# A change to a kernel

A Trainium2 kernel in raw Bass. Each change is traced through the code before it is run; then its result is given, and at the end why.

## The inputs

The reference program's inputs, by name, type and shape:

~~~text
dense_ctx: float32 [2048, 16]
ids: int32 [2048, 39]
tbl_0: float32 [125000, 64]
tbl_1: float32 [1000, 64]
tbl_2: float32 [1250, 64]
tbl_3: float32 [1000, 64]
tbl_4: float32 [125000, 64]
tbl_5: float32 [125000, 64]
tbl_6: float32 [1250, 64]
tbl_7: float32 [12500, 64]
tbl_8: float32 [12500, 64]
tbl_9: float32 [12500, 64]
tbl_10: float32 [1000, 64]
tbl_11: float32 [1250, 64]
tbl_12: float32 [1000, 64]
tbl_13: float32 [12500, 64]
tbl_14: float32 [12500, 64]
tbl_15: float32 [1250, 64]
tbl_16: float32 [1000, 64]
tbl_17: float32 [12500, 64]
tbl_18: float32 [1250, 64]
tbl_19: float32 [1000, 64]
tbl_20: float32 [1000, 64]
tbl_21: float32 [1000, 64]
tbl_22: float32 [1250, 64]
tbl_23: float32 [1000, 64]
tbl_24: float32 [1000, 64]
tbl_25: float32 [12500, 64]
tbl_26: float32 [1250, 64]
tbl_27: float32 [1000, 64]
tbl_28: float32 [1000, 64]
tbl_29: float32 [1000, 64]
tbl_30: float32 [1000, 64]
tbl_31: float32 [1000, 64]
tbl_32: float32 [1000, 64]
tbl_33: float32 [1000, 64]
tbl_34: float32 [1250, 64]
tbl_35: float32 [12500, 64]
tbl_36: float32 [1000, 64]
tbl_37: float32 [1000, 64]
tbl_38: float32 [1000, 64]
W_top1: float32 [757, 512]
b_top1: float32 [512]
W_top2: float32 [512, 256]
b_top2: float32 [256]
W_top3: float32 [256, 1]
~~~

## The kernel

This version passes the check below.

~~~python
from contextlib import ExitStack
import concourse.bass as bass
from concourse import mybir
ALU = mybir.AluOpType
ACT = mybir.ActivationFunctionType
AX = mybir.AxisListType
F32 = mybir.dt.float32
BF16 = mybir.dt.bfloat16
F32R = mybir.dt.float32r
I32 = mybir.dt.int32
FIRST = 0
P = 128
BATCH = 2048
CHUNK = 512
CHUNKS = BATCH // CHUNK
TILES = CHUNK // P
DIM = 64
FIELDS = 39
DENSE = 16
VOCAB = [125000, 1000, 1250, 1000, 125000, 125000, 1250, 12500, 12500, 12500, 1000, 1250, 1000, 12500, 12500,
         1250, 1000, 12500, 1250, 1000, 1000, 1000, 1250, 1000, 1000, 12500, 1250, 1000, 1000, 1000, 1000,
         1000, 1000, 1000, 1250, 12500, 1000, 1000, 1000]
SHELVES = 125
SPLIT = 112
W8, W10, WMID = 8, 10, 100
F8 = [f for f in range(FIELDS) if VOCAB[f] == SHELVES * W8]
F10 = [f for f in range(FIELDS) if VOCAB[f] == SHELVES * W10]
EARLY = F8 + F10
LARGE = [f for f in range(FIELDS) if VOCAB[f] > SHELVES * WMID]
MIDDLE = [f for f in range(FIELDS) if VOCAB[f] == SHELVES * WMID]
NMID = 2
LATE = LARGE + MIDDLE
ORDER = EARLY + LATE
NE, NL = len(EARLY), len(LATE)
NFETCH = NL - NMID
NHOT = NE + NMID
LANE = 32
PER_GROUP = P // LANE
GROUPS = NE // PER_GROUP
GROUP_W = [W8 if ORDER[g * PER_GROUP] in F8 else W10 for g in range(GROUPS)]
G8 = GROUP_W.count(W8)
BATCHES = [(0, 3), (3, G8), (G8, GROUPS)]
PARTS = 3
RE, RL = PARTS * NE, PARTS * NL
PIECE = 25
PIECES = WMID // PIECE
STAGES = 4
PAIRS = FIELDS * (FIELDS - 1) // 2
EARLY_PAIRS = NE * (NE - 1) // 2
KCH = 6
KROWS = [P, P, EARLY_PAIRS - 2 * P, P, P, PAIRS - EARLY_PAIRS + DENSE - 2 * P]
H1, H2 = 512, 256
M1, M2 = H1 // P, H2 // P
ROUND = 12582912.0
QR_ROWS = CHUNKS * NHOT
C_PART, C_J8, C_J10, C_INV, C_OFF, C_NEGW = range(6)
O_SUM = 0
O_E1 = O_SUM + GROUPS * RE
O_E2 = O_E1 + KCH * P
O_L1 = O_E2 + 3 * P
O_L2 = O_L1 + P
O_ID = O_L2 + 3 * P
O_SLOT = O_ID + P
NCONST = O_SLOT + WMID
MID_TILES = min(TILES, CHUNK // (NMID * WMID))
MID_STEPS = {1: [0], 2: [0, 2], 4: [0, 2, 4, 6]}[TILES // MID_TILES]
GROUP_STEPS = [7, 9, 11, 13, 15, 17, 19]
SUM_STEPS = GROUP_STEPS[1:] + [21]
ROW_STEPS = {2: 2, 3: 3}
NEXT_ROW_STEPS = {0: 15, 1: 23}
PIECE_STEPS = [12, 15, 18, 20, 22]
ZRING = 3
def build_tower(nc, ids_rows, ids_cols, dense_t, tab8, tab10, late_tables, w1, w2, columns, fconst, bconst, out):
    assert EARLY_PAIRS <= 3 * P and sum(KROWS) == w1.shape[0] and QR_ROWS <= P
    with ExitStack() as ctx:
        def sb(name, shape, dt):
            return ctx.enter_context(nc.sbuf_tensor(name, shape, dt))
        def ps(name):
            return ctx.enter_context(nc.psum_tensor(name, [P, CHUNK], F32))
        def sem(name):
            return ctx.enter_context(nc.semaphore(name))
        shelf_dram = nc.dram_tensor("shelf_scratch", (CHUNKS, NHOT, CHUNK), BF16, kind="Internal").ap()
        slot_dram = nc.dram_tensor("slot_scratch", (CHUNKS, NHOT, CHUNK), BF16, kind="Internal").ap()
        fc = sb("fc", [P, 6], F32)
        bc = sb("bc", [P, NCONST], BF16)
        shelf_h = sb("shelf_h", [QR_ROWS, CHUNK], BF16)
        slot_h = sb("slot_h", [QR_ROWS, CHUNK], BF16)
        idc = sb("idc", [P, CHUNKS * TILES * NL], I32)
        idx = sb("idx", [P, TILES, NL], I32)
        mid_shelf = sb("mid_shelf", [P, CHUNKS * TILES, NMID], F32)
        mid_slot = sb("mid_slot", [P, CHUNKS * TILES * NMID], F32)
        stage = sb("stage", [P, STAGES, PER_GROUP * W10 * DIM], F32)
        tsum = sb("tsum", [P, NE, W10], F32)
        trest = sb("trest", [P, NE, W10], F32)
        tparts = sb("tparts", [P, NE, LANE], BF16)
        msum = sb("msum", [P, NMID, WMID], F32)
        mrest = sb("mrest", [P, NMID, WMID], F32)
        mparts = sb("mparts", [P, NMID, PARTS, WMID], BF16)
        shelf_b = sb("shelf_b", [P, NHOT, CHUNK], BF16)
        slot_b = sb("slot_b", [P, GROUPS, CHUNK], BF16)
        onehot = sb("onehot", [P, NHOT, CHUNK], BF16)
        picked = sb("picked", [P, GROUPS, CHUNK], BF16)
        mid_picked = sb("mid_picked", [P, MID_TILES * NMID, WMID], F32)
        rows = sb("rows", [P, TILES, NL, DIM], F32)
        rsum = sb("rsum", [P, TILES, NL], F32)
        rrest = sb("rrest", [P, 2, TILES, NL], F32)
        rparts = sb("rparts", [P, TILES, PARTS, NL], BF16)
        s_early = sb("s_early", [RE, CHUNK], BF16)
        s_late = sb("s_late", [RL, CHUNK], BF16)
        factor = sb("factor", [P, CHUNK], F32)
        z = sb("z", [P, CHUNK], F32)
        idr = factor[0:QR_ROWS, :].bitcast(I32)
        shelf_f = z[0:QR_ROWS, :]
        z_hi = sb("z_hi", [P, ZRING, CHUNK], F32R)
        z_lo = sb("z_lo", [P, ZRING, CHUNK], F32R)
        dense = sb("dense", [DENSE, CHUNK], F32)
        w1_hi = sb("w1_hi", [P, KCH, H1], F32R)
        w1_lo = sb("w1_lo", [P, KCH, H1], F32R)
        w2_sb = sb("w2_sb", [P, M1, H2], F32)
        cols = sb("cols", [P, 2 * M2 + M1], F32)
        w3_sb, b1_sb, b2_sb = cols[:, 0:M2], cols[:, M2:M2 + M1], cols[:, M2 + M1:]
        hidden = sb("hidden", [P, M1 + M2, CHUNK], F32)
        w1_raw = hidden
        h1, h2 = hidden[:, 0:M1, :], hidden[:, M1:, :]
        y_sb = sb("y_sb", [1, CHUNK], F32)
        look = ps("look")
        early = ps("early")
        pa = ps("pa")
        pb = ps("pb")
        ph = [ps(f"ph{m}") for m in range(M1)]
        FIRST_BANKS = [look, ph[3]]
        SPREAD_BANKS = ph[0:3]
        sum_w = bc[:, O_SUM:O_E1].rearrange("p (g s) -> p g s", g=GROUPS)
        ident = bc[:, O_ID:O_ID + P]
        slots = bc[:, O_SLOT:NCONST]
        ids_in = sem("ids_in")
        consts_in = sem("consts_in")
        bconst_in = sem("bconst_in")
        idc_in = sem("idc_in")
        dense_in = sem("dense_in")
        w1_in = sem("w1_in")
        w2_in = sem("w2_in")
        w1_rounded = sem("w1_rounded")
        w1_split = sem("w1_split")
        stage_in = [sem(f"stage_in{i}") for i in range(STAGES)]
        stage_summed = sem("stage_summed")
        shelf_calc = sem("shelf_calc")
        shelf_spread = sem("shelf_spread")
        shelf_copied = sem("shelf_copied")
        shelf_ready = sem("shelf_ready")
        slot_ready = sem("slot_ready")
        mid_calc = sem("mid_calc")
        scratch_shelf = sem("scratch_shelf")
        scratch_slot = sem("scratch_slot")
        shelf_in = [sem(f"shelf_in{g}") for g in range(GROUPS + 1)]
        slot_in = [sem(f"slot_in{n}") for n in range(PER_GROUP)]
        zeroed = sem("zeroed")
        table_split = sem("table_split")
        tparts_ready = sem("tparts_ready")
        mid_split = sem("mid_split")
        mparts_ready = sem("mparts_ready")
        onehot_ready = sem("onehot_ready")
        mid_onehot_ready = sem("mid_onehot_ready")
        looked_up = sem("looked_up")
        picked_ready = sem("picked_ready")
        mid_looked_up = sem("mid_looked_up")
        mid_ready = sem("mid_ready")
        idx_ready = sem("idx_ready")
        rows_in = [sem(f"rows_in{t}") for t in range(TILES)]
        rows_summed = [sem(f"rows_summed{t}") for t in range(TILES)]
        row_split = sem("row_split")
        rparts_ready = sem("rparts_ready")
        early_acc = sem("early_acc")
        early_ready = sem("early_ready")
        late_acc = sem("late_acc")
        late_ready = sem("late_ready")
        selected = sem("selected")
        factor_ready = sem("factor_ready")
        z_product = sem("z_product")
        dense_placed = sem("dense_placed")
        z_hi_ready = sem("z_hi_ready")
        z_lo_ready = sem("z_lo_ready")
        h1_acc = sem("h1_acc")
        h1_ready = sem("h1_ready")
        h2_acc = sem("h2_acc")
        h2_ready = sem("h2_ready")
        y_acc = sem("y_acc")
        y_ready = sem("y_ready")
        y_out = sem("y_out")
        block = ctx.enter_context(nc.Block())
        @block.sync
        def _(sp):
            sp.dma_start(idr[:, :], ids_rows).then_inc(ids_in, 16)
            sp.dma_start(fc[:, :], fconst).then_inc(consts_in, 16)
            def to_stage(use, n, src):
                if use >= STAGES:
                    sp.wait_ge(stage_summed, use - STAGES + 1)
                for a, b in ((0, SPLIT), (SPLIT, SHELVES)):
                    sp.dma_start(stage[a:b, use % STAGES, 0:n], src[a:b, :]).then_inc(stage_in[use % STAGES], 16)
            def load_group(g):
                n = PER_GROUP * GROUP_W[g] * DIM
                to_stage(g, n, tab8[:, g * n:(g + 1) * n] if g < G8 else tab10[:, (g - G8) * n:(g - G8 + 1) * n])
            def load_shelves(c, first, last):
                for g in range(first, last):
                    a, b = g * PER_GROUP, min((g + 1) * PER_GROUP, NHOT)
                    sp.dma_start(shelf_b[:, a:b, :],
                                 shelf_dram[bass.ds(c, 1), a:b, :].rearrange("c f n -> c (f n)").partition_broadcast(P)
                                 ).then_inc(shelf_in[g], 16)
            def load_slots(c):
                for lane in range(PER_GROUP):
                    sp.dma_start(slot_b[lane * LANE:(lane + 1) * LANE, :, :],
                                 slot_dram[bass.ds(c, 1), 0:NE, :].rearrange("c (g l) n -> l c g n", l=PER_GROUP)[lane]
                                 .partition_broadcast(LANE)).then_inc(slot_in[lane], 16)
            load_group(0)
            load_group(1)
            sp.wait_ge(slot_ready, 1)
            sp.dma_start(slot_dram.rearrange("c f n -> (c f) n"), slot_h[:, :]).then_inc(scratch_slot, 16)
            load_group(2)
            sp.dma_start(shelf_dram.rearrange("c f n -> (c f) n"), shelf_h[:, :]).then_inc(scratch_shelf, 16)
            sp.wait_ge(scratch_slot, 16)
            load_slots(0)
            for g in range(3, GROUPS):
                load_group(g)
            a = 0
            for k in range(KCH):
                for r0, r1 in ((0, SPLIT), (SPLIT, KROWS[k])):
                    sp.dma_start(w1_raw[r0:r1, k, :], w1[a + r0:a + r1, :]).then_inc(w1_in, 16)
                a += KROWS[k]
            sp.dma_start(w2_sb[:, :, :], w2.rearrange("(k p) n -> p k n", p=P)).then_inc(w2_in, 16)
            sp.wait_ge(scratch_shelf, 16)
            sp.wait_ge(onehot_ready, GROUPS)
            load_shelves(1, 0, 3)
            sp.wait_ge(picked_ready, GROUPS)
            load_slots(1)
            sp.wait_ge(rows_in[TILES - 1], 16 * NL)
            load_shelves(1, 3, GROUPS + 1)
            for i in range(NMID):
                for q in range(PIECES):
                    src = late_tables[NFETCH + i].rearrange("(q r) d -> q (r d)", q=SHELVES)
                    to_stage(GROUPS + i * PIECES + q, PIECE * DIM, src[:, q * PIECE * DIM:(q + 1) * PIECE * DIM])
            with sp.Fori(2, CHUNKS) as c:
                sp.wait_ge(onehot_ready, c * GROUPS)
                load_shelves(c, 0, GROUPS)
                sp.wait_ge(mid_onehot_ready, c - 1)
                load_shelves(c, GROUPS, GROUPS + 1)
                sp.wait_ge(picked_ready, c * GROUPS)
                load_slots(c)
        @block.gpsimd
        def _(pool):
            pool.dma_start(idc[:, :], ids_cols).then_inc(idc_in, 16)
            pool.wait_ge(idc_in, 16)
            def fetch(c, t, fields):
                pool.tensor_copy(idx[:, t, 0:fields], idc[:, bass.ds((c * TILES + t) * NL, fields)]
                                 ).then_inc(idx_ready, 1)
                pool.wait_ge(idx_ready, c * TILES + t + 1)
                pool.nop(nofuse=True)
                for k in range(fields):
                    pool.indirect_dma_start(rows[:, t, k, :], None, late_tables[k],
                                            bass.IndirectOffsetOnAxis(ap=idx[:, t, k:k + 1], axis=0)
                                            ).then_inc(rows_in[t], 16)
            for t in range(TILES):
                fetch(0, t, NL)
            with pool.Fori(1, CHUNKS) as c:
                for t in range(TILES):
                    pool.wait_ge(rows_summed[t], c)
                    fetch(c, t, NFETCH)
        def rows_landed(c, first):
            return 16 * NL if first else 16 * NL + 16 * NFETCH * c
        @block.vector
        def _(dve):
            dve.wait_ge(ids_in, 16)
            dve.wait_ge(consts_in, 16)
            dve.tensor_scalar(shelf_f[:, :], idr[:, :], fc[0:QR_ROWS, C_INV:C_INV + 1],
                              fc[0:QR_ROWS, C_OFF:C_OFF + 1], ALU.mult, ALU.add).then_inc(shelf_calc, 1)
            dve.wait_ge(shelf_calc, 1)
            dve.tensor_scalar(shelf_h[:, :], shelf_f[:, :], ROUND, ROUND, ALU.add,
                              ALU.subtract).then_inc(shelf_ready, 1)
            dve.wait_ge(shelf_ready, 1)
            dve.scalar_tensor_tensor(out=slot_h[:, :], in0=shelf_h[:, :], scalar=fc[0:QR_ROWS, C_NEGW:C_NEGW + 1],
                                     in1=idr[:, :], op0=ALU.mult, op1=ALU.add).then_inc(slot_ready, 1)
            dve.memset(tparts[:, :, :], 0.0).then_inc(zeroed, 1)
            dve.wait_ge(idc_in, 16)
            mid_ids = idc[:, :].rearrange("p (t k) -> p t k", k=NL)[:, :, NFETCH:NL]
            dve.tensor_scalar(mid_shelf[:, :, :], mid_ids, 1.0 / WMID, 0.5 / WMID - 0.5, ALU.mult,
                              ALU.add).then_inc(mid_calc, 1)
            dve.wait_ge(mid_calc, 1)
            dve.tensor_scalar(mid_shelf[:, :, :], mid_shelf[:, :, :], ROUND, ROUND, ALU.add,
                              ALU.subtract).then_inc(mid_calc, 1)
            dve.wait_ge(mid_calc, 2)
            dve.scalar_tensor_tensor(out=mid_slot[:, :].rearrange("p (t k) -> p t k", k=NMID),
                                     in0=mid_shelf[:, :, :], scalar=-float(WMID), in1=mid_ids, op0=ALU.mult,
                                     op1=ALU.add).then_inc(mid_calc, 1)
            def split(value, rest, part, calc, base, done):
                dve.tensor_copy(part(0), value).then_inc(calc, 1)
                dve.wait_ge(calc, base + 1)
                dve.tensor_tensor(rest(0), value, part(0), ALU.subtract).then_inc(calc, 1)
                dve.wait_ge(calc, base + 2)
                dve.tensor_copy(part(1), rest(0)).then_inc(calc, 1)
                dve.wait_ge(calc, base + 3)
                dve.tensor_tensor(rest(1), rest(0), part(1), ALU.subtract).then_inc(calc, 1)
                dve.wait_ge(calc, base + 4)
                dve.tensor_copy(part(2), rest(1)).then_inc(done, 1)
            def sum_stage(use, n, o):
                dve.wait_ge(stage_in[use % STAGES], 32 * (use // STAGES + 1))
                dve.tensor_reduce(o, stage[0:SHELVES, use % STAGES, 0:n * DIM].rearrange("p (r d) -> p r d", d=DIM),
                                  AX.X, ALU.add).then_inc(stage_summed, 1)
            def onehots(c, g):
                a, b = g * PER_GROUP, min((g + 1) * PER_GROUP, NHOT)
                if c is FIRST:
                    dve.wait_ge(shelf_copied, b)
                else:
                    dve.wait_ge(shelf_in[g], 16 * c)
                dve.tensor_scalar(onehot[0:SHELVES, a:b, :], shelf_b[0:SHELVES, a:b, :],
                                  fc[0:SHELVES, C_PART:C_PART + 1], None, ALU.is_equal
                                  ).then_inc(onehot_ready if g < GROUPS else mid_onehot_ready, 1)
            def pick(c, g, bank):
                if g == 0:
                    for lane in range(PER_GROUP):
                        dve.wait_ge(slot_in[lane], 16 * (c + 1))
                dve.wait_ge(looked_up, c * GROUPS + g + 1)
                j = C_J8 if GROUP_W[g] == W8 else C_J10
                dve.scalar_tensor_tensor(out=picked[:, g, :], in0=slot_b[:, g, :], scalar=fc[:, j:j + 1],
                                         in1=bank[:, :], op0=ALU.is_equal, op1=ALU.mult).then_inc(picked_ready, 1)
            def pick_middle(c, r):
                dve.wait_ge(mid_looked_up, (c - 1) * (TILES // MID_TILES) + r + 1)
                if r == 0:
                    dve.wait_ge(mid_calc, 3)
                else:
                    dve.wait_ge(mid_ready, ((c - 1) * TILES + r * MID_TILES) * NMID)
                for n in range(MID_TILES):
                    t = r * MID_TILES + n
                    for i in range(NMID):
                        at = n * NMID + i
                        dve.scalar_tensor_tensor(out=mid_picked[:, at, :], in0=slots,
                                                 scalar=mid_slot[:, bass.ds((c * TILES + t) * NMID + i, 1)],
                                                 in1=look[:, at * WMID:(at + 1) * WMID], op0=ALU.is_equal,
                                                 op1=ALU.mult, accum_out=rsum[:, t, NFETCH + i:NFETCH + i + 1]
                                                 ).then_inc(mid_ready, 1)
            def sum_rows(c, t, first):
                n = NL if first else NFETCH
                dve.wait_ge(rows_in[t], rows_landed(c, first))
                dve.tensor_reduce(rsum[:, t, 0:n], rows[:, t, 0:n, :], AX.X, ALU.add).then_inc(rows_summed[t], 1)
            def split_rows(c, first):
                for t in range(TILES):
                    dve.wait_ge(rows_summed[t], c + 1)
                if not first:
                    dve.wait_ge(mid_ready, c * TILES * NMID)
                split(rsum[:, :, :], lambda i: rrest[:, i, :, :], lambda i: rparts[:, :, i, :], row_split, 4 * c,
                      rparts_ready)
            def multiply(c, k):
                if not (k == 0 and c is FIRST):
                    dve.wait_ge(z_lo_ready, c * KCH + k)
                dve.wait_ge(factor_ready, c * KCH + k + 1)
                dve.tensor_tensor(z[0:KROWS[k], :], factor[0:KROWS[k], :], pb[0:KROWS[k], :],
                                  ALU.mult).then_inc(z_product, 1)
            def remainder(c, k):
                dve.wait_ge(z_hi_ready, c * KCH + k + 1)
                dve.tensor_tensor(z_lo[0:KROWS[k], k % ZRING, :], z[0:KROWS[k], :],
                                  z_hi[0:KROWS[k], k % ZRING, :].bitcast(F32), ALU.subtract).then_inc(z_lo_ready, 1)
            for n, (a, b) in enumerate(BATCHES):
                w = GROUP_W[a]
                for g in range(a, b):
                    sum_stage(g, PER_GROUP * w, tsum[0:SHELVES, g * PER_GROUP:(g + 1) * PER_GROUP, 0:w])
                    if n == 0:
                        onehots(FIRST, g)
                    if g == a and n == 1:
                        for later in range(b - 2, GROUPS):
                            onehots(FIRST, later)
                    if g == a and n > 0:
                        for done in range(*BATCHES[n - 1]):
                            pick(0, done, FIRST_BANKS[done % 2])
                dve.wait_ge(stage_summed, b)
                if n == 0:
                    dve.wait_ge(zeroed, 1)
                fa, fb = a * PER_GROUP, b * PER_GROUP
                split(tsum[0:SHELVES, fa:fb, 0:w], lambda i: (trest, tsum)[i][0:SHELVES, fa:fb, 0:w],
                      lambda i: tparts[0:SHELVES, fa:fb, i * w:(i + 1) * w], table_split, 4 * n, tparts_ready)
            for g in range(*BATCHES[-1]):
                pick(0, g, FIRST_BANKS[g % 2])
            def split_w1(k):
                dve.wait_ge(w1_rounded, k + 1)
                dve.tensor_tensor(w1_lo[0:KROWS[k], k, :], w1_raw[0:KROWS[k], k, :],
                                  w1_hi[0:KROWS[k], k, :].bitcast(F32), ALU.subtract).then_inc(w1_split, 1)
            split_w1(0)
            sum_rows(0, 0, True)
            multiply(FIRST, 0)
            split_w1(1)
            remainder(0, 0)
            sum_rows(0, 1, True)
            multiply(0, 1)
            split_w1(2)
            remainder(0, 1)
            def sum_middle(n):
                i, q = divmod(n, PIECES)
                sum_stage(GROUPS + n, PIECE, msum[0:SHELVES, i, q * PIECE:(q + 1) * PIECE])
                if q == PIECES - 1:
                    dve.wait_ge(stage_summed, GROUPS + n + 1)
                    split(msum[0:SHELVES, i, :], lambda n: (mrest, msum)[n][0:SHELVES, i, :],
                          lambda n: mparts[0:SHELVES, i, n, :], mid_split, 4 * i, mparts_ready)
            def step(c, first=False, last=False):
                if not first:
                    for g in range(0, 0 if last else 3):
                        onehots(c + 1, g)
                    multiply(c, 0)
                    for g in range(3, 3 if last else 4):
                        onehots(c + 1, g)
                    remainder(c, 0)
                    for g in range(4, 4 if last else 6):
                        onehots(c + 1, g)
                    multiply(c, 1)
                    for g in range(6, 6 if last else 7):
                        onehots(c + 1, g)
                    remainder(c, 1)
                for k in range(KCH):
                    if first and k >= 1 and k + 2 < KCH:
                        split_w1(k + 2)
                    for m in range(M1):
                        at = k * M1 + m
                        if not last:
                            if at == 4 and first:
                                onehots(c + 1, 0)
                            if at in GROUP_STEPS:
                                g = GROUP_STEPS.index(at)
                                if g + 1 < GROUPS and first:
                                    onehots(c + 1, g + 1)
                                pick(c + 1, g, look)
                            if at == 18:
                                onehots(c + 1, GROUPS)
                        if m == {1: 1}.get(k, 1) and 0 < k < KCH - 1:
                            remainder(c, k + 1)
                        for t in ROW_STEPS:
                            if at == ROW_STEPS[t]:
                                sum_rows(c, t, first)
                        for t in NEXT_ROW_STEPS:
                            if at == NEXT_ROW_STEPS[t] and not last:
                                sum_rows(c + 1, t, False)
                        if at in MID_STEPS and not first:
                            pick_middle(c, MID_STEPS.index(at))
                        if at == 3:
                            split_rows(c, first)
                        if first and at in PIECE_STEPS:
                            sum_middle(PIECE_STEPS.index(at))
                    if k < 4:
                        multiply(c, k + 2)
                for n in range(len(PIECE_STEPS), NMID * PIECES if first else 0):
                    sum_middle(n)
            step(0, first=True)
            with dve.Fori(1, CHUNKS - 1) as c:
                step(c)
            step(CHUNKS - 1, last=True)
        @block.scalar
        def _(act):
            act.dma_start(bc[:, :], bconst).then_inc(bconst_in, 16)
            act.dma_start(dense[:, :], dense_t[:, 0:CHUNK]).then_inc(dense_in, 16)
            act.dma_start(cols[:, :], columns).then_inc(w2_in, 16)
            for f in range(NE):
                act.wait_ge(shelf_spread, f + 1)
                act.copy(shelf_b[:, f, :], SPREAD_BANKS[f % 3][:, :]).then_inc(shelf_copied, 1)
            act.wait_ge(w1_in, 16 * 2 * KCH)
            for k in range(KCH):
                act.copy(w1_hi[0:KROWS[k], k, :], w1_raw[0:KROWS[k], k, :]).then_inc(w1_rounded, 1)
            def round_z(c, k, last=False):
                act.wait_ge(selected, c * KCH + k + 1)
                act.copy(factor[0:KROWS[k], :], pa[0:KROWS[k], :]).then_inc(factor_ready, 1)
                act.wait_ge(z_product, c * KCH + k + 1)
                if k == KCH - 1:
                    act.wait_ge(dense_in, 16 * (c + 1))
                    act.copy(z[0:DENSE, :], dense[:, :]).then_inc(dense_placed, 1)
                    act.wait_ge(dense_placed, c + 1)
                    if not last:
                        act.dma_start(dense[:, :], dense_t[:, bass.ds((c + 1) * CHUNK, CHUNK)]).then_inc(dense_in, 16)
                act.copy(z_hi[0:KROWS[k], k % ZRING, :], z[0:KROWS[k], :]).then_inc(z_hi_ready, 1)
            act.wait_ge(early_acc, 1)
            act.copy(s_early[:, :], early[0:RE, :]).then_inc(early_ready, 1)
            act.wait_ge(w2_in, 32)
            round_z(0, 0)
            round_z(0, 1)
            def step(c, first=False, last=False):
                for k in range(KCH):
                    if k == 1:
                        act.wait_ge(late_acc, c + 1)
                        act.copy(s_late[:, :], look[0:RL, :]).then_inc(late_ready, 1)
                    if k < 4:
                        round_z(c, k + 2, last)
                for m in range(M1):
                    if m == M2 and not last:
                        act.wait_ge(early_acc, c + 2)
                        act.copy(s_early[:, :], early[0:RE, :]).then_inc(early_ready, 1)
                    act.wait_ge(h1_acc, c * M1 + m + 1)
                    act.activation(h1[:, m, :], ph[m][:, :], ACT.Relu, bias=b1_sb[:, m:m + 1]).then_inc(h1_ready, 1)
                if not last:
                    round_z(c + 1, 0)
                    round_z(c + 1, 1)
                for m in range(M2):
                    act.wait_ge(h2_acc, c * M2 + m + 1)
                    act.activation(h2[:, m, :], ph[m][:, :], ACT.Relu, bias=b2_sb[:, m:m + 1]).then_inc(h2_ready, 1)
                act.wait_ge(y_acc, c + 1)
                if not first:
                    act.wait_ge(y_out, 16 * c)
                act.copy(y_sb[:, :], ph[2][0:1, :]).then_inc(y_ready, 1)
                act.wait_ge(y_ready, c + 1)
                act.dma_start(out[:, bass.ds(c * CHUNK, CHUNK)], y_sb[:, :]).then_inc(y_out, 16)
            step(0, first=True)
            with act.Fori(1, CHUNKS - 1) as c:
                step(c)
            step(CHUNKS - 1, last=True)
            act.wait_ge(y_out, 16 * CHUNKS)
        @block.tensor
        def _(pe):
            pe.wait_ge(bconst_in, 16)
            def lookup(c, g, bank):
                pe.wait_ge(onehot_ready, c * GROUPS + g + 1)
                for lane in range(PER_GROUP):
                    f = g * PER_GROUP + lane
                    mm = pe.matmul(bank[lane * LANE:(lane + 1) * LANE, :], tparts[0:SHELVES, f, :],
                                   onehot[0:SHELVES, f, :], start=True, stop=True)
                mm.then_inc(looked_up, 1)
            def sum_lanes(c, g):
                pe.wait_ge(picked_ready, c * GROUPS + g + 1)
                mm = pe.matmul(early[0:RE, :], sum_w[:, g, :], picked[:, g, :], start=(g == 0),
                               stop=(g == GROUPS - 1))
                if g == GROUPS - 1:
                    mm.then_inc(early_acc, 1)
            def lookup_middle(c, r):
                if r == 0:
                    pe.wait_ge(mid_onehot_ready, c)
                    pe.wait_ge(mparts_ready, NMID)
                else:
                    pe.wait_ge(mid_ready, ((c - 1) * TILES + r * MID_TILES) * NMID)
                for n in range(MID_TILES):
                    t = r * MID_TILES + n
                    for i in range(NMID):
                        a = (n * NMID + i) * WMID
                        for part in range(PARTS):
                            mm = pe.matmul(look[:, a:a + WMID], onehot[0:SHELVES, NE + i, t * P:(t + 1) * P],
                                           mparts[0:SHELVES, i, part, :], start=(part == 0), stop=(part == PARTS - 1))
                mm.then_inc(mid_looked_up, 1)
            def transpose_late(c, first):
                pe.wait_ge(rparts_ready, c + 1)
                if not first:
                    pe.wait_ge(mid_ready, c * TILES * NMID)
                for t in range(TILES):
                    mm = pe.matmul(look[0:RL, t * P:(t + 1) * P], rparts[:, t, :, :].rearrange("p a f -> p (a f)"),
                                   ident, start=True, stop=True)
                mm.then_inc(late_acc, 1)
            def select(c, k):
                n = KROWS[k]
                def pick_rows(bank, o_early=None, o_late=None):
                    if o_early is not None:
                        mm = pe.matmul(bank[0:n, :], bc[0:RE, o_early:o_early + n], s_early[:, :],
                                       start=True, stop=o_late is None)
                    if o_late is not None:
                        mm = pe.matmul(bank[0:n, :], bc[0:RL, o_late:o_late + n], s_late[:, :],
                                       start=o_early is None, stop=True)
                    return mm
                if k == 0:
                    pe.wait_ge(early_ready, c + 1)
                if k == 3:
                    pe.wait_ge(late_ready, c + 1)
                if not (k == 0 and c is FIRST):
                    pe.wait_ge(z_product, c * KCH + k)
                pick_rows(pa, O_E1 + k * P, O_L1 if k == 5 else None)
                if k < 3:
                    pick_rows(pb, O_E2 + k * P).then_inc(selected, 1)
                else:
                    pick_rows(pb, None, O_L2 + (k - 3) * P).then_inc(selected, 1)
            pe.wait_ge(shelf_ready, 1)
            for f in range(NE):
                if f >= 3:
                    pe.wait_ge(shelf_copied, f - 2)
                pe.matmul(SPREAD_BANKS[f % 3][:, :], ident[0:QR_ROWS, f:f + 1].to_broadcast([QR_ROWS, P]),
                          shelf_h[:, :], start=True, stop=True).then_inc(shelf_spread, 1)
            for a, b in BATCHES:
                for g in range(a, b):
                    pe.wait_ge(tparts_ready, BATCHES.index((a, b)) + 1)
                    if g >= 2:
                        pe.wait_ge(picked_ready, g - 1)
                    lookup(0, g, FIRST_BANKS[g % 2])
                    if g > 0:
                        sum_lanes(0, g - 1)
            sum_lanes(0, GROUPS - 1)
            select(FIRST, 0)
            select(0, 1)
            pe.wait_ge(w2_in, 32)
            def step(c, first=False, last=False):
                for k in range(KCH):
                    pe.wait_ge(z_hi_ready, c * KCH + k + 1)
                    if first:
                        pe.wait_ge(w1_split, k + 1)
                    n = KROWS[k]
                    for m in range(M1):
                        if k == 0 and m == 2 and not first:
                            pe.wait_ge(y_ready, c)
                        hi, lo = w1_hi[0:n, k, m * P:(m + 1) * P], w1_lo[0:n, k, m * P:(m + 1) * P]
                        pe.matmul(ph[m][:, :], hi, z_hi[0:n, k % ZRING, :], start=(k == 0), stop=False)
                        pe.matmul(ph[m][:, :], lo, z_hi[0:n, k % ZRING, :], start=False, stop=False)
                        if m == 0:
                            pe.wait_ge(z_lo_ready, c * KCH + k + 1)
                        mm = pe.matmul(ph[m][:, :], hi, z_lo[0:n, k % ZRING, :], start=False, stop=(k == KCH - 1))
                        if k == KCH - 1:
                            mm.then_inc(h1_acc, 1)
                        at = k * M1 + m
                        if not last and at in GROUP_STEPS:
                            g = GROUP_STEPS.index(at)
                            if g > 0:
                                pe.wait_ge(picked_ready, (c + 1) * GROUPS + g)
                            else:
                                pe.wait_ge(late_ready, c + 1)
                            lookup(c + 1, g, look)
                        if not last and at in SUM_STEPS:
                            sum_lanes(c + 1, SUM_STEPS.index(at))
                        if not first and at in MID_STEPS:
                            lookup_middle(c, MID_STEPS.index(at))
                        if at == 5:
                            transpose_late(c, first)
                    if k < 4:
                        select(c, k + 2)
                if not last:
                    select(c + 1, 0)
                for k in range(M1):
                    pe.wait_ge(h1_ready, c * M1 + max(k + 1, M2))
                    for m in range(M2):
                        mm = pe.matmul(ph[m][:, :], w2_sb[:, k, m * P:(m + 1) * P], h1[:, k, :],
                                       start=(k == 0), stop=(k == M1 - 1))
                        if k == M1 - 1:
                            mm.then_inc(h2_acc, 1)
                    if k == 1 and not last:
                        select(c + 1, 1)
                for m in range(M2):
                    pe.wait_ge(h2_ready, c * M2 + m + 1)
                    mm = pe.matmul(ph[2][0:1, :], w3_sb[:, m:m + 1], h2[:, m, :], start=(m == 0),
                                   stop=(m == M2 - 1))
                mm.then_inc(y_acc, 1)
            step(0, first=True)
            with pe.Fori(1, CHUNKS - 1) as c:
                step(c)
            step(CHUNKS - 1, last=True)
def _pairs():
    early = [(a, b) for a in range(NE) for b in range(a + 1, NE)]
    late = [(a, b) for a in range(NE) for b in range(NE, FIELDS)]
    late += [(a, b) for a in range(NE, FIELDS) for b in range(a + 1, FIELDS)]
    late[2 * P:2 * P] = [None] * DENSE
    return [early[0:P], early[P:2 * P], early[2 * P:], late[0:P], late[P:2 * P], late[2 * P:]]
def _w1_rows(np):
    index = {pair: n for n, pair in enumerate(zip(*(x.tolist() for x in np.triu_indices(FIELDS, k=1))))}
    rows, dense = [], PAIRS
    for chunk in _pairs():
        for pair in chunk:
            if pair is None:
                rows.append(dense)
                dense += 1
            else:
                rows.append(index[tuple(sorted((ORDER[pair[0]], ORDER[pair[1]])))])
    return np.array(rows)
def _shape_constants(np):
    fconst = np.zeros((P, 6), np.float32)
    p = np.arange(P)
    fconst[:, C_PART] = p
    for col, w in ((C_J8, W8), (C_J10, W10)):
        r = p % LANE
        fconst[:, col] = np.where(r < PARTS * w, r % w, -1)
    for row in range(QR_ROWS):
        f = row % NHOT
        w = VOCAB[ORDER[f]] // SHELVES if f < NE else WMID
        fconst[row, C_INV] = 1.0 / w
        fconst[row, C_OFF] = 0.5 / w - 0.5
        fconst[row, C_NEGW] = -w
    bconst = np.zeros((P, NCONST), np.float32)
    for g in range(GROUPS):
        w = GROUP_W[g]
        for lane in range(PER_GROUP):
            for i in range(PARTS):
                a = lane * LANE + i * w
                bconst[a:a + w, O_SUM + g * RE + i * NE + g * PER_GROUP + lane] = 1
    for k, chunk in enumerate(_pairs()):
        for r, pair in enumerate(chunk):
            for place, o_early, o_late in zip(pair or (), (O_E1 + k * P, O_E2 + k * P), (O_L1, O_L2 + (k - 3) * P)):
                for i in range(PARTS):
                    if place < NE:
                        bconst[i * NE + place, o_early + r] = 1
                    else:
                        bconst[i * NL + place - NE, o_late + r] = 1
    bconst[p, O_ID + p] = 1
    bconst[:, O_SLOT:] = np.arange(WMID)
    return fconst, bconst
def kernel(**inputs):
    import numpy as np
    import concourse.bacc as bacc
    from concourse.bass_utils import run_bass_kernel_spmd
    nc = bacc.Bacc("TRN2", target_bir_lowering=False, num_devices=1)
    arrays = {}
    def dram(name, a):
        a = np.ascontiguousarray(a)
        arrays[name] = a
        return nc.dram_tensor(name, a.shape, mybir.dt.from_np(a.dtype), kind="ExternalInput").ap()
    ids = np.asarray(inputs["ids"])
    hot = np.array(EARLY + LATE[NFETCH:])
    by_field = ids.T[hot].reshape(NHOT, CHUNKS, CHUNK).transpose(1, 0, 2).reshape(QR_ROWS, CHUNK)
    by_row = ids[:, np.array(LATE)].reshape(BATCH // P, P, NL).transpose(1, 0, 2).reshape(P, -1)
    def shelves(fields):
        return np.concatenate([np.asarray(inputs[f"tbl_{f}"]).reshape(SHELVES, -1) for f in fields], axis=1)
    columns = np.concatenate([np.asarray(inputs[n]).reshape(-1, P).T for n in ("W_top3", "b_top1", "b_top2")], axis=1)
    fconst, bconst = _shape_constants(np)
    out = nc.dram_tensor("out", (1, BATCH), F32, kind="ExternalOutput").ap()
    build_tower(
        nc, dram("ids_rows", by_field), dram("ids_cols", by_row), dram("dense_t", np.asarray(inputs["dense_ctx"]).T),
        dram("tab8", shelves(F8)), dram("tab10", shelves(F10)), [dram(f"tab_{f}", inputs[f"tbl_{f}"]) for f in LATE],
        dram("w1", np.asarray(inputs["W_top1"])[_w1_rows(np)]), dram("w2", inputs["W_top2"]),
        dram("columns", columns), dram("fconst", fconst), dram("bconst", bconst.astype(np.dtype("bfloat16"))), out)
    r = run_bass_kernel_spmd(nc, [arrays], core_ids=[0])
    return r.results[0]["out"].reshape(BATCH, 1)
~~~

## The check

Each version is built for the chip and then run in the instruction-level simulator with its race detector on. The run must end, and the outputs must be finite and agree with the reference within bounds. A version can fail by a data race, a semaphore race, a deadlock, NaN or inf, wrong values, a read of memory that it has not written, or a refusal by the build. The simulator fills memory that was never written with NaN and refuses most reads of bytes that still belong to an earlier tile. The race detector takes semaphore waits and drains, with what follows from them, as order. Queue order serves between TensorE's matmuls and transposes, except in the row-tile case below; on another engine it does not order a compute instruction's write after an earlier compute instruction's read, whatever the distance. It also counts as data races, when nothing orders them, two engines on one PSUM bank and 32-partition quadrant, reads included; two matmuls from different row tiles of one tiling mode into one bank and quadrant; and two Pool instructions in which different Q7 cores both read or both write the same 16 partitions, the cores being counted from each operand's start partition. A wait on an engine's compute instruction covers its earlier compute instructions. Most reads of SBUF or PSUM bytes last written under another tensor's name are refused, padding included.

## Change 1, to the kernel above

~~~diff
--- before.py
+++ after.py
@@ -68,6 +68,8 @@
 SUM_STEPS = GROUP_STEPS[1:] + [21]
 ROW_STEPS = {2: 2, 3: 3}
 NEXT_ROW_STEPS = {0: 15, 1: 23}
+HOT_STEPS = {3: 10, 4: 12, 5: 14, 6: 16}
+AHEAD = 3
 PIECE_STEPS = [12, 15, 18, 20, 22]
 ZRING = 3
 def build_tower(nc, ids_rows, ids_cols, dense_t, tab8, tab10, late_tables, w1, w2, columns, fconst, bconst, out):
@@ -136,6 +138,7 @@
         ids_in = sem("ids_in")
         consts_in = sem("consts_in")
         bconst_in = sem("bconst_in")
+        select_in = sem("select_in")
         idc_in = sem("idc_in")
         dense_in = sem("dense_in")
         w1_in = sem("w1_in")
@@ -216,6 +219,7 @@
             sp.wait_ge(slot_ready, 1)
             sp.dma_start(slot_dram.rearrange("c f n -> (c f) n"), slot_h[:, :]).then_inc(scratch_slot, 16)
             load_group(2)
+            sp.dma_start(bc[:, 0:O_ID], bconst[:, 0:O_ID]).then_inc(select_in, 16)
             sp.dma_start(shelf_dram.rearrange("c f n -> (c f) n"), shelf_h[:, :]).then_inc(scratch_shelf, 16)
             sp.wait_ge(scratch_slot, 16)
             load_slots(0)
@@ -357,25 +361,38 @@
                 dve.wait_ge(z_hi_ready, c * KCH + k + 1)
                 dve.tensor_tensor(z_lo[0:KROWS[k], k % ZRING, :], z[0:KROWS[k], :],
                                   z_hi[0:KROWS[k], k % ZRING, :].bitcast(F32), ALU.subtract).then_inc(z_lo_ready, 1)
-            for n, (a, b) in enumerate(BATCHES):
+            def sum_group(g):
+                w = GROUP_W[g]
+                sum_stage(g, PER_GROUP * w, tsum[0:SHELVES, g * PER_GROUP:(g + 1) * PER_GROUP, 0:w])
+            def split_groups(n):
+                a, b = BATCHES[n]
                 w = GROUP_W[a]
-                for g in range(a, b):
-                    sum_stage(g, PER_GROUP * w, tsum[0:SHELVES, g * PER_GROUP:(g + 1) * PER_GROUP, 0:w])
-                    if n == 0:
-                        onehots(FIRST, g)
-                    if g == a and n == 1:
-                        for later in range(b - 2, GROUPS):
-                            onehots(FIRST, later)
-                    if g == a and n > 0:
-                        for done in range(*BATCHES[n - 1]):
-                            pick(0, done, FIRST_BANKS[done % 2])
                 dve.wait_ge(stage_summed, b)
                 if n == 0:
                     dve.wait_ge(zeroed, 1)
                 fa, fb = a * PER_GROUP, b * PER_GROUP
                 split(tsum[0:SHELVES, fa:fb, 0:w], lambda i: (trest, tsum)[i][0:SHELVES, fa:fb, 0:w],
                       lambda i: tparts[0:SHELVES, fa:fb, i * w:(i + 1) * w], table_split, 4 * n, tparts_ready)
-            for g in range(*BATCHES[-1]):
+            for g in (0, 1, 2):
+                sum_group(g)
+                onehots(FIRST, g)
+            split_groups(0)
+            for g in (3, 4):
+                onehots(FIRST, g)
+            for g in (0, 1):
+                pick(0, g, FIRST_BANKS[g % 2])
+            sum_group(3)
+            pick(0, 2, FIRST_BANKS[0])
+            onehots(FIRST, 5)
+            sum_group(4)
+            split_groups(1)
+            onehots(FIRST, 6)
+            sum_group(5)
+            for g in (3, 4):
+                pick(0, g, FIRST_BANKS[g % 2])
+            sum_group(6)
+            split_groups(2)
+            for g in (5, 6):
                 pick(0, g, FIRST_BANKS[g % 2])
             def split_w1(k):
                 dve.wait_ge(w1_rounded, k + 1)
@@ -398,19 +415,9 @@
                     split(msum[0:SHELVES, i, :], lambda n: (mrest, msum)[n][0:SHELVES, i, :],
                           lambda n: mparts[0:SHELVES, i, n, :], mid_split, 4 * i, mparts_ready)
             def step(c, first=False, last=False):
-                if not first:
-                    for g in range(0, 0 if last else 3):
+                if not first and not last:
+                    for g in range(AHEAD):
                         onehots(c + 1, g)
-                    multiply(c, 0)
-                    for g in range(3, 3 if last else 4):
-                        onehots(c + 1, g)
-                    remainder(c, 0)
-                    for g in range(4, 4 if last else 6):
-                        onehots(c + 1, g)
-                    multiply(c, 1)
-                    for g in range(6, 6 if last else 7):
-                        onehots(c + 1, g)
-                    remainder(c, 1)
                 for k in range(KCH):
                     if first and k >= 1 and k + 2 < KCH:
                         split_w1(k + 2)
@@ -424,7 +431,10 @@
                                 if g + 1 < GROUPS and first:
                                     onehots(c + 1, g + 1)
                                 pick(c + 1, g, look)
-                            if at == 18:
+                            for g in HOT_STEPS:
+                                if at == HOT_STEPS[g] and not first:
+                                    onehots(c + 1, g)
+                            if at == 22:
                                 onehots(c + 1, GROUPS)
                         if m == {1: 1}.get(k, 1) and 0 < k < KCH - 1:
                             remainder(c, k + 1)
@@ -442,15 +452,25 @@
                             sum_middle(PIECE_STEPS.index(at))
                     if k < 4:
                         multiply(c, k + 2)
-                for n in range(len(PIECE_STEPS), NMID * PIECES if first else 0):
-                    sum_middle(n)
+                if not last:
+                    pieces = list(range(len(PIECE_STEPS), NMID * PIECES)) if first else []
+                    multiply(c + 1, 0)
+                    for n in pieces[0:1]:
+                        sum_middle(n)
+                    remainder(c + 1, 0)
+                    multiply(c + 1, 1)
+                    for n in pieces[1:2]:
+                        sum_middle(n)
+                    remainder(c + 1, 1)
+                    for n in pieces[2:]:
+                        sum_middle(n)
             step(0, first=True)
             with dve.Fori(1, CHUNKS - 1) as c:
                 step(c)
             step(CHUNKS - 1, last=True)
         @block.scalar
         def _(act):
-            act.dma_start(bc[:, :], bconst).then_inc(bconst_in, 16)
+            act.dma_start(bc[:, O_ID:], bconst[:, O_ID:]).then_inc(bconst_in, 16)
             act.dma_start(dense[:, :], dense_t[:, 0:CHUNK]).then_inc(dense_in, 16)
             act.dma_start(cols[:, :], columns).then_inc(w2_in, 16)
             for f in range(NE):
@@ -570,6 +590,7 @@
                     pe.wait_ge(shelf_copied, f - 2)
                 pe.matmul(SPREAD_BANKS[f % 3][:, :], ident[0:QR_ROWS, f:f + 1].to_broadcast([QR_ROWS, P]),
                           shelf_h[:, :], start=True, stop=True).then_inc(shelf_spread, 1)
+            pe.wait_ge(select_in, 16)
             for a, b in BATCHES:
                 for g in range(a, b):
                     pe.wait_ge(tparts_ready, BATCHES.index((a, b)) + 1)
~~~

### Trace

1. Hunks in order.
 - Constants: `HOT_STEPS = {3: 10, 4: 12, 5: 14, 6: 16}` and `AHEAD = 3`, the positions of onehot groups.
 - New semaphore `select_in`.
 - SP: loads `bc[:, 0:O_ID]` after `load_group(2)`, +16 on `select_in`.
 - DVE prologue: the BATCHES loop is unrolled by hand over `tsum`, `trest`, `tparts`, `onehot`, `picked`, and banks `look` and `ph[3]`.
 - DVE step head: only `onehots(c + 1, 0..2)` stays; multiply/remainder for k = 0, 1 leave.
 - DVE body: onehots 3..6 at `at` 10, 12, 14, 16 when not first; the middle onehot moves from 18 to 22.
 - DVE step tail: multiply/remainder (c+1, 0) and (c+1, 1), with middle pieces 5 and 6 between and 7 after in the first step.
 - ACT: loads only `bc[:, O_ID:]`.
 - PE: `pe.wait_ge(select_in, 16)` after the spreads.

2. Sizes. VOCAB holds twenty 1000s, eight 1250s, eight 12500s and three 125000s. NE = 28, GROUPS = 7, G8 = 5, BATCHES = (0,3), (3,5), (5,7), NL = 11, NFETCH = 9, NHOT = 30, MID_STEPS = [0, 2]. O_ID = 588 + 768 + 384 + 128 + 384 = 2252. The two DMAs cover columns 0..2251 and 2252 to NCONST, disjoint and together complete.

3. Does any reader of `bc` precede its half? The spreads read `ident`, after `bconst_in` 16. `sum_w` and the O_E/O_L columns are first read by `sum_lanes(0, 0)` and `select`, behind `pe.wait_ge(select_in, 16)`. `transpose_late` reads `ident`, already waited for. DVE reads `slots` in `pick_middle` after `mid_looked_up`, incremented by PE after its `bconst_in` wait. The count 16 is one whole DMA on its own semaphore, and the Trainium skill's DMA page says only the full 16 means all data landed. Closed.

4. Can `select_in` stall PE in a cycle? Before that DMA, SP waits only for `slot_ready`, which DVE raises from `ids_in` and `consts_in`. Groups 0..2 need no stage wait. PE has already issued all 28 spreads, so ACT's copies and DVE's onehots proceed. No cycle.

5. DVE prologue, stage side. Sums run 0, 1, 2, 3, 4, 5, 6. Group 3 uses slot 3 with no SP wait. Groups 4, 5, 6 need `stage_summed` 1, 2, 3, met by the first three sums. `split_groups(1)` waits for 5 and `split_groups(2)` for 7. `table_split` bases 0, 4, 8 still follow one another, four increments each. tsum and trest ranges are fields 0..11, 12..19, 20..27, so a later sum never meets a split in flight.

6. Prologue, PE side. `onehot_ready` rises for groups 0, 1, 2, 3, 4, 5, 6 in order, and picks run 0..6.
 - Pick 0 needs lookup 0 (`tparts_ready` 1, onehot 1); pick 1 needs lookup 1 on `ph[3]`, which has no picked wait.
 - Lookup 2 on `look` needs `picked_ready` 1, then pick 2 runs.
 - Lookup 3 needs `tparts_ready` 2, onehot 4 and picked 2. Lookup 4 needs picked 3; the fifth onehot came before pick 0.
 - Picks 3 and 4 come after split 1, `onehots(FIRST, 6)` and sum 5, none of which needs them.
 - Lookup 5 needs `tparts_ready` 3 and picked 4; lookup 6 needs picked 5, given by pick 5.
 No cycle. Each overwrite of a bank waits for the pick that read it two groups before.

7. Slots: pick 0 waits for `slot_in[0..3]` at 16; `load_slots(0)` needs only `scratch_slot`. The memset of `tparts` is still waited for through `zeroed` before split 0. Onehots wait for `shelf_copied` 4, 8, …, 28.

8. Step 0. Pre-step code still makes multiply and remainder (0,0), (0,1). Onehots (1,0) at 4 and (1,1..6) at 7..17 are untouched. Does moving `onehots(1, 7)` to 22 block anything? Its reader is `lookup_middle(1, 0)` in step 1. SP's Fori c = 2 waits for `mid_onehot_ready` 1 only after loading groups 0..6, whose wait `onehot_ready` 14 is met by index 17.

9. Tail of step 0: `multiply(1, 0)` waits for `z_lo_ready` 6 (remainder (0,5), at k = 4) and `factor_ready` 7. ACT's copy needs `selected` 7, which PE gives with `select(c + 1, 0)` after `early_ready` 2 and `z_product` 6. DVE has already done all picks and multiply (0,5). Then `sum_middle(5)` waits for use 12, loaded once `stage_summed` is 9, piece 1 at index 15. Remainder (1,0) waits for `z_hi_ready` 7 from ACT. Multiply (1,1) waits for `selected` 8 through ACT; PE issues that after k == 1 of layer two, needing `h1_ready` and `z_product` 7. Pieces 6 and 7 follow with uses 13 and 14, needing `stage_summed` 10 and 11. The last gives `mparts_ready` 2, first required in PE's step 1. No cycle.

10. Are the buffers free at the moved points? `z`: the wait for `z_lo_ready` orders DVE's reads, and remainder had waited for `z_hi_ready`, so ACT's read is over. `z_lo[0]` was last read by PE at (0,3), before `select(1, 0)`, whose `selected` leads to `z_hi_ready` 7. `z_lo[1]` was read at (0,4), also before. `pb` is rewritten only after `z_product`.

11. Middle trip c = 1. The head writes onehot groups 0..2 for chunk 2 after `shelf_in[g]` 32, whose SP wait was met in step 0. PE's old reads of those groups ended before `looked_up` 8..14, waited for by the picks in step 0. Groups 3..6 come at 10, 12, 14, 16; PE looks them up at 13, 15, 17, 19. The count reaches 18, 19, 20, 21 in order, as `(c+1)*GROUPS + g + 1` demands. DVE's pick at 13 comes after the onehot at 10.

12. Middle onehot in trip 1: index 22 overwrites fields 28 and 29 for chunk 2. PE read chunk 1's in `lookup_middle(1, 0)` and `(1, 1)`, and `pick_middle` waited for `mid_looked_up` 1 and 2. SP loads `shelf_in[7]` 32 after `mid_onehot_ready` 1. Chunk 3 in trip 2 runs alike: `onehot_ready` 21 exists by index 16 of trip 1, `mid_onehot_ready` 2 at its 22.

13. Last: step 3 has no head and no tail. Multiply and remainder (3,0), (3,1) came from trip 2's tail. The first multiply in its k loop is `multiply(3, 2)`, whose `z_lo_ready` 20 is met by remainder (3,1). Every (c, k) occurs exactly once. `c is FIRST` is false for c + 1.

14. Removed waits: DVE used to pass `factor_ready` and `z_hi_ready` after the head onehots. Does something at the head rely on them? Onehot writes rest on `looked_up`, `shelf_b` reads on `shelf_in`. `pick_middle` rests on `mid_looked_up`, and PE writes `look` there after `picked_ready` of the last group through `sum_lanes`. Closed. Operand kinds are unchanged; only one semaphore is added.

15. Weighing: no fault was found. The riskiest new accesses are the tail's `z` and `z_lo` writes, closed by `dve.wait_ge(z_lo_ready, c * KCH + k)` and `dve.wait_ge(z_hi_ready, c * KCH + k + 1)`, and the split `bc`, closed by `pe.wait_ge(select_in, 16)`. The forecast is that the version passes.

Verdict before the run: it passes the check (chance of passing: 92 in 100).

### Result

The version passed the check.

## Why change 1 passed

A near version failed with a semaphore race:

~~~text
SemaphoreRace: SP (I-62) increments semaphore 102:bconst_in from 16 to 32 and is not ordered after PE (I-1301)'s wait for it >= 16, which can be met by Activation (I-1030) (incremented it to 16) and also by this update: on hardware the wait may pass after either.
~~~

From that version to this one (the hunks that bear on the fault; 3 others are left out):

~~~diff
--- before.py
+++ after.py
@@ -138,4 +139,5 @@
         consts_in = sem("consts_in")
         bconst_in = sem("bconst_in")
+        select_in = sem("select_in")
         idc_in = sem("idc_in")
         dense_in = sem("dense_in")
@@ -218,5 +220,5 @@
             sp.dma_start(slot_dram.rearrange("c f n -> (c f) n"), slot_h[:, :]).then_inc(scratch_slot, 16)
             load_group(2)
-            sp.dma_start(bc[:, 0:O_ID], bconst[:, 0:O_ID]).then_inc(bconst_in, 16)
+            sp.dma_start(bc[:, 0:O_ID], bconst[:, 0:O_ID]).then_inc(select_in, 16)
             sp.dma_start(shelf_dram.rearrange("c f n -> (c f) n"), shelf_h[:, :]).then_inc(scratch_shelf, 16)
             sp.wait_ge(scratch_slot, 16)
@@ -587,5 +591,5 @@
                 pe.matmul(SPREAD_BANKS[f % 3][:, :], ident[0:QR_ROWS, f:f + 1].to_broadcast([QR_ROWS, P]),
                           shelf_h[:, :], start=True, stop=True).then_inc(shelf_spread, 1)
-            pe.wait_ge(bconst_in, 32)
+            pe.wait_ge(select_in, 16)
             for a, b in BATCHES:
                 for g in range(a, b):
~~~

The easiest place to break was the split load of `bc`. ACT loads columns 2252 upwards and raises `bconst_in`. SP loads 0..2251, and nothing orders that DMA against PE's first wait. PE needs the ACT half for `ident` in the spreads, then the SP half for `sum_w` and the selection columns.

The passing version gives the SP half its own `.then_inc(select_in, 16)`, and PE has `pe.wait_ge(select_in, 16)` before the first `lookup` and `sum_lanes`. Each wait then has a single DMA behind it.

The near version put both halves on `bconst_in` and waited for 16, then 32. The message names the fault: SP I-62 takes the semaphore from 16 to 32 without being ordered after PE I-1301's wait for 16, which Activation I-1030 or SP's update can meet. A wait met by SP's half would let the spreads read `ident` before it landed. The deciding rule, that different unordered increments must not be able to meet one wait, comes from the message. The Trainium skill's DMA page supports it: two DMAs in flight on one semaphore can fill each other's count.

The moved DVE work holds because `multiply` and `remainder` keep their own waits, and each (c, k) pair still occurs once.

The trace in hindsight. The forecast was right. Step 3 decided it: two halves, two semaphores, and each reader behind its own wait.

Step 6 has one false item: "lookup 6 needs picked 5, given by pick 5". The wait is `g - 1` = 5, and picks 0..4 already make 5, so pick 4 gives it; pick 5 makes 6. The same step's rule of two groups before is correct, so its conclusion stands.

These recounts hold: O_ID 2252, `z_lo_ready` 6 and 20, `onehot_ready` 14, 18..21, and the stage waits 9, 10 and 11. The result settles for the simulator that the DVE tail neither deadlocks nor races. A chip run is not run. No step rested on left-out lines.

To carry over. When one load is split into DMAs issued from two engines, check whether a wait for the first half could also be met by the second half's increment, and whether every reader of each half sits behind a wait for that half.
